# A change to a kernel

A Trainium2 kernel in raw Bass. Each change is traced through the code before it is run; then its result is given, and at the end why.

## The inputs

From the reference program:

~~~python
kernel_name = 'mk_gnn_resnorm_d4_gnn_r64_6b2bac'
~~~

The reference program's inputs, by name, type and shape:

~~~text
x: float32 [128, 768]
src: int32 [2048]
dst: int32 [2048]
edge_attr_32: float32 [2048, 32]
edge_type_3: int32 [2048]
node_type_6: int32 [128]
L0_gnn_W1: float32 [768, 6144]
L0_gnn_a_src1: float32 [8, 768]
L0_gnn_a_dst1: float32 [8, 768]
L0_gnn_b1: float32 [6144]
L0_gnn_W2: float32 [6144, 768]
L0_gnn_a_src2: float32 [1, 768]
L0_gnn_a_dst2: float32 [1, 768]
L0_gnn_b2: float32 [768]
L1_gnn_W_type: float32 [6, 768, 768]
L1_gnn_b_type: float32 [6, 768]
L1_gnn_msg_W1: float32 [1536, 768]
L1_gnn_msg_b1: float32 [768]
L1_gnn_msg_W2: float32 [768, 768]
L1_gnn_msg_b2: float32 [768]
L1_gnn_edge_W1: float32 [32, 192]
L1_gnn_edge_b1: float32 [192]
L1_gnn_edge_W2: float32 [192, 1]
L1_gnn_edge_b2: float32 [1]
L1_gnn_agg_W1: float32 [768, 768]
L1_gnn_agg_b1: float32 [768]
L1_gnn_agg_W2: float32 [768, 768]
L1_gnn_agg_b2: float32 [768]
L1_gnn_out_W: float32 [768, 768]
L1_gnn_out_b: float32 [768]
L1_gnn_ln_g: float32 [768]
L1_gnn_ln_b: float32 [768]
L2_gnn_W1: float32 [768, 2048]
L2_gnn_a1_src: float32 [4, 512]
L2_gnn_a1_dst: float32 [4, 512]
L2_gnn_b1: float32 [2048]
L2_gnn_W2: float32 [2048, 768]
L2_gnn_a2_src: float32 [1, 768]
L2_gnn_a2_dst: float32 [1, 768]
L2_gnn_b2: float32 [768]
L3_gnn_W1: float32 [3, 768, 768]
L3_gnn_q1: float32 [768, 4]
L3_gnn_k1: float32 [768, 4]
L3_gnn_b1: float32 [768]
L3_gnn_W2: float32 [3, 768, 768]
L3_gnn_q2: float32 [768, 1]
L3_gnn_k2: float32 [768, 1]
L3_gnn_b2: float32 [768]
~~~

## The kernel

This version passes the check below. Parts that the changes do not touch are left out, as marked.

~~~python
from contextlib import ExitStack
import concourse.bass as bass
from concourse import mybir
F32 = mybir.dt.float32
F32R = mybir.dt.float32r
BF16 = mybir.dt.bfloat16
F16 = mybir.dt.float16
I32 = mybir.dt.int32
U32 = mybir.dt.uint32
ALU = mybir.AluOpType
ACT = mybir.ActivationFunctionType
P = 128
D = 768
KT = D // P
HALF = D // 2
E = 2048
ET = E // P
EA = 32
H4 = D // 4
TYPES = 6
REL = 3
H0 = 8
H2 = 4
C2 = 512
H3 = 4
C3 = D // H3
SLOPE = 0.2
EPS = 1e-5
TINY = 1e-16
BIG = 1e30
RAW = 8
PIECED = 2
PARTS = 4
FIRST = 2
LAG = 2
CHUNK = 3 * D
NB = H0 * KT + H2 * (C2 // P) + 2 * KT
def build(nc, io, out):
    ctx = ExitStack()
    with ctx:
        def sb(name, shape, dt=F32):
            return ctx.enter_context(nc.sbuf_tensor(name, shape, dt))
        def ps(name):
            return ctx.enter_context(nc.psum_tensor(name, [P, 2, 512], F32))
        def sem(name):
            return ctx.enter_context(nc.semaphore(name))
        chunks = []
        def tiles(w):
            return w.rearrange("(k p) n -> p k n", p=P)
        def add(view):
            chunks.append(view)
            return len(chunks) - 1
# ... lines 53 to 81 left out
        L3W = {}
# ... lines 83 to 87 left out
        N = len(chunks)
        SPLIT = [(L0W1[FIRST, 0], h) for h in range(2)]
# ... lines 90 to 95 left out
        X = sb("X", [P, D])
# ... lines 97 to 99 left out
        G = sb("G", [P, 6, D])
        Hs = sb("Hs", [P, 2, D])
        tmp = sb("tmp", [P, 3, D])
        elT = sb("elT", [P, 3, D])
        bias = sb("bias", [P, 6, D])
        ident = sb("ident", [P, P])
        ones = sb("ones", [P, P])
        iota = sb("iota", [P, REL * P], I32)
        iota16 = sb("iota16", [P, REL * P], F16)
        iotap = sb("iotap", [P, 1], I32)
        cnt3 = sb("cnt3", [P, REL, P])
        far3 = sb("far3", [P, REL, P])
        cnt = sb("cnt", [P, P])
        far = sb("far", [P, P])
        att = sb("att", [P, 3, P])
        tyb = sb("tyb", [P, P], I32)
        biasT = sb("biasT", [P, NB])
        idx = sb("idx", [P, 3, ET], I32)
        idf = sb("idf", [P, 2, ET])
        tyo = sb("tyo", [TYPES, P])
        sewr = sb("sewr", [1, P])
        ew = sb("ew", [P, ET])
        ewhl = sb("ewhl", [P, ET, 2], F32R)
        sew = sb("sew", [P, 1])
        eb2 = sb("eb2", [P, 1])
        alph = sb("alph", [P, 2, 4])
        red = sb("red", [P, 2])
        low3 = sb("low3", [P, 2])
        inv3 = sb("inv3", [P, H3 + 1])
        qk = sb("qk", [P, KT, 8])
        qkn = sb("qkn", [P, 10, REL])
        st = sb("st", [P, 2, 6])
        mv = sb("mv", [P, 4])
        neghalf = sb("neghalf", [P, 1])
        pq = parts[:, 0:4 * D].rearrange("p (a b) -> p a b", a=4)
        el = parts[:, 4 * D:8 * D].rearrange("p (a b) -> p a b", a=4)
        oh = parts[:, 8 * D:8 * D + 2 * ET * P].rearrange("p (t j n) -> p t j n", t=ET, j=2)
        ohe = parts[:, 8 * D + 2 * ET * P:8 * D + 3 * ET * P].rearrange("p (t n) -> p t n", t=ET)
        whi = parts[:, 0:2 * CHUNK].rearrange("p (s k c) -> p s k c", s=PARTS, k=3)
        wlo = parts[:, 2 * CHUNK:4 * CHUNK].rearrange("p (s k c) -> p s k c", s=PARTS, k=3)
        xhi = parts[:, 4 * CHUNK:4 * CHUNK + D]
        xlo = parts[:, 4 * CHUNK + D:4 * CHUNK + 2 * D]
        ohk = bias[:, 0:4, :].rearrange("p a b -> p (a b)").bitcast(BF16).rearrange("p (t n) -> p t n", t=ET)
        ohd = bias[:, 4:6, :].rearrange("p a b -> p (a b)")[:, 0:ET * P // 2].bitcast(BF16).rearrange("p (t n) -> p t n", t=ET)
        eW1 = bias[:, 5, D - 2 * H4:D - H4]
        eW2 = bias[:, 5, D - H4:D]
        ejunk = bias[:, 5, 0:H4]
        ea = lay[:, 0, 0:ET * EA].rearrange("p (t c) -> p t c", t=ET)
        hid = G[:, 0:4, :].rearrange("p a b -> p (a b)").rearrange("p (t c) -> p t c", t=ET)
        bst = Hs[0:NB, 1, 0:P]
        bty = Hs[0:TYPES, 1, :]
        b2row = elT[0:1, 0, :]
        rows = G[:, :, :].rearrange("p a b -> p (a b)").bitcast(I32)
# ... lines 153 to 157 left out
        HP, AC, TP, SB = (ps(name) for name in ("HP", "AC", "TP", "SB"))
        def two(pair):
            return pair[:, :, 0:HALF]
        def ea_T(q):
            if q < 3:
                return lay[:, 1:3, :].rearrange("p a b -> p (a b)")[:, q * 512:(q + 1) * 512]
            return elT[:, 2, 0:512]
        def gather_pair(t):
            return (TP, HP, SB)[t % 3]
        def hidden_bank(n):
            return (TP if n < 6 else SB)[:, n % 2, :]
        def cols(buf):
            return buf.rearrange("p (h n) -> p h n", h=2)
        def half(buf, h):
            return buf[:, h * HALF:(h + 1) * HALF]
        def block_of(pair, c):
            return pair[:, c // 3, (c % 3) * P:(c % 3 + 1) * P]
        def three(ap):
            return ap.rearrange("p (k n) -> p k n", n=P)
# ... lines 177 to 179 left out
        def ev(name):
            if name not in made:
                made[name] = sem(name)
            return made[name]
        RN = REL * P
        def by_parity(buf, v):
            return buf[:, v % 2 * RN:(v % 2 + 1) * RN]
        def score3(v):
            return by_parity(Hs[:, 1, :], v)
        def weight3(v):
            return by_parity(tmp[:, 2, :], v)
        def weight3_T(v):
            return by_parity(Hs[:, 0, :], v)
        def bank3(v, j):
            return (SB, AC)[v % 2][:, j, 0:RN]
        G0, G0F, G2, G2F = 0, H0, H0 + 1, H0 + 1 + H2
        NG = G2F + 1
        FINALS = (G0F, G2F)
        def width(g):
            return C2 if G2 <= g < G2F else D
        def inner(g):
            return g if g <= G0F else g - 1
        def arow(g):
            return [G[:, 2 * (g % 3) + j, 0:width(g)] for j in range(2)]
        def hbuf(g):
            return Hs[:, g % 2, 0:width(g)]
        def dot_of(g, j):
            return alph[:, g % 2, j:j + 1]
        def hbank(g):
            return HP[:, g % 2, :]
        def elbuf(g):
            return elT[:, inner(g) % 3, 0:width(g)]
        def lag(g):
            return LAG if g < G0F else H2
        def shape_of(n):
            _, k, c = chunks[n].shape
            return k, c
        def w_of(n):
            k, c = shape_of(n)
            return raw[:, n % RAW, 0:k * c].rearrange("p (k c) -> p k c", k=k)
        def hi_of(k):
            return whi[:, k % PARTS, :, :]
        def lo_of(k):
            return wlo[:, k % PARTS, :, :]
        def half_of(k):
            n, h = SPLIT[k]
            return w_of(n)[:, :, h * HALF:(h + 1) * HALF]
        def chunk_part(n):
            return 0 if n in [L0W1[i, 0] for i in range(H0)] + [L3W[y, r, 0] for y in (1, 2) for r in range(REL)] else 1
        def first_halves(k):
            return sum(1 for n, h in SPLIT[:k + 1] if h == 0)
        block = ctx.enter_context(nc.Block())
        BIAS_SLOT = {"L0_gnn_b2": 0, "L1_gnn_msg_b1": 1, "L1_gnn_out_b": 3, "L1_gnn_ln_g": 2, "L1_gnn_ln_b": 4,
                     "L2_gnn_b2": 1, "L3_gnn_b2": 0, "L3_gnn_b1": 5}
        def bc(v):
            return v.partition_broadcast(P)
        def bias_of(name):
            return bias[:, BIAS_SLOT[name], :]
        @block.sync
        def _(sp):
            def chunk(n):
                if n < PIECED:
                    for j in range(3):
                        sp.dma_start(w_of(n)[:, j, :], chunks[n][:, j, :]).then_inc(raw_landed[n % RAW] if j == 2 else ev(f"piece{n}{j}"), 16)
                    return
                if n >= RAW:
                    sp.wait_ge(used, n - RAW + 1)
                sp.dma_start(w_of(n), chunks[n]).then_inc(raw_landed[n % RAW], 16)
            def load_bias(name):
                sp.dma_start(bias_of(name), bc(io[name])).then_inc(ev("ld_" + name), 16)
            def load_arow(g):
                if g < G0F:
                    a, b = io["L0_gnn_a_src1"][g], io["L0_gnn_a_dst1"][g]
                elif g == G0F:
                    a, b = io["L0_gnn_a_src2"][0], io["L0_gnn_a_dst2"][0]
                elif g < G2F:
                    a, b = io["L2_gnn_a1_src"][g - G2], io["L2_gnn_a1_dst"][g - G2]
                else:
                    a, b = io["L2_gnn_a2_src"][0], io["L2_gnn_a2_dst"][0]
                src, dst = arow(g)
                sp.dma_start(src, bc(a)).then_inc(ev(f"arow{g}"), 16)
                sp.dma_start(dst, bc(b)).then_inc(ev(f"arow{g}"), 16)
            def rows_of(name):
                return io[name].rearrange("(a n) -> a n", n=P)
# ... lines 264 to 333 left out
        def _(pe):
            def wait_chunk(n):
                pe.wait_ge(raw_landed[n % RAW], 16 * (n // RAW + 1))
            def dense(outs, left, n, kts, start, stop, mid=None, halves_out=None):
                k, c = shape_of(n)
                w = w_of(n)
                if n < PIECED:
                    for j, kt in enumerate(kts):
                        if j < 2:
                            pe.wait_ge(ev(f"piece{n}{j}"), 16)
                        else:
                            wait_chunk(n)
                        for o, (a, b) in outs:
                            last = pe.matmul(o, left(kt), w[:, j, a:b], start=start and j == 0, stop=stop and j == k - 1)
                    last.then_inc(used, 1)
                    return
                wait_chunk(n)
                for i, (o, (a, b)) in enumerate(outs):
                    for j, kt in enumerate(kts):
                        if i == len(outs) - 1 and j == k - 1 and mid:
                            mid()
                        last = pe.matmul(o, left(kt), w[:, j, a:b], start=start and j == 0, stop=stop and j == k - 1)
                    if halves_out and i == 0:
                        last.then_inc(ev(halves_out), 1)
                last.then_inc(used, 1)
# ... lines 359 to 372 left out
            def dense_split(pair, n):
                a = chunk_part(n)
                for h in range(2):
                    split_half(pair[:, h, 0:HALF], n, h, a == 0, a == 1)
            def keep_busy(n, bank):
                for _ in range(n):
                    pe.matmul(bank[:, 0:P], ones[:, :], ident[:, :], start=True, stop=True)
            def left_x(kt):
                return xT[:, kt * P:(kt + 1) * P]
            def halves(pair):
                return [(pair[:, h, 0:HALF], (h * HALF, (h + 1) * HALF)) for h in range(2)]
            def transpose_half(k, src, h):
                if k == 0:
                    pe.wait_ge(ev("ld_x"), 16)
                else:
                    pe.wait_ge(ev(f"ts_src{h}"), k)
                for j in range(3):
                    c = (3 * h + j) * P
                    last = pe.transpose(block_of(TP, 3 * h + j), src[:, c:c + P], ident[:, :])
                last.then_inc(ev("ts_out"), 1)
            def transposes(k, src):
                for h in range(2):
                    transpose_half(k, src, h)
            def xt_ready(k, h):
                pe.wait_ge(ev(f"xt{h}"), k + 1)
            def w1(g, a, n, k, mid=None):
                if a == 0 and g not in (G0, G2) and not (g == G2 + 1):
                    pe.wait_ge(ev("h_out"), inner(g) if g < G0F else inner(g) - 1)
                if g in (G0, G2):
                    xt_ready(k, a)
                o = halves(HP) if width(g) == D else [(hbank(g), (0, C2))]
                if (n, 0) in SPLIT:
                    if g == FIRST and a == 0:
                        pe.wait_ge(ev("x_lo"), 1)
                    dense_split(HP, n)
                    return
                dense(o, left_x, n, range(3 * a, 3 * a + 3), a == 0, a == 1, mid)
            def spread(g):
                pe.wait_ge(ev("asrc"), g + 1)
                if inner(g) > 0 or g in FINALS:
                    pe.wait_ge(ev("scored"), g)
                if g in FINALS:
                    for h in range(2):
                        last = pe.matmul(SB[:, 0, 0:P], dot_of(g, 2 * h).broadcast_to((P, P)), ident[:, :],
                                         start=h == 0, stop=h == 1)
                else:
                    last = pe.matmul(SB[:, 0, 0:P], dot_of(g, 0).broadcast_to((P, P)), ident[:, :], start=True, stop=True)
                last.then_inc(ev("spread"), 1)
            def turn(g):
                pe.wait_ge(ev("weights"), g + 1)
                if g == 0:
                    pe.wait_ge(ev("biasT"), 1)
                else:
                    pe.wait_ge(ev("turned_out"), g)
                pe.transpose(SB[:, 1, 0:P], wt, ident[:, :]).then_inc(ev("turned"), 1)
            def aggregate_T(g):
                pe.wait_ge(ev("turned_out"), g + 1)
                if inner(g) > 0:
                    pe.wait_ge(ev("z"), inner(g))
                for k in range(width(g) // P):
                    last = pe.matmul(block_of(TP, k), hbuf(g)[:, k * P:(k + 1) * P], wtT, start=True, stop=True)
                last.then_inc(ev("summed"), 1)
            def w2(g, a, n, first, final, mid=None):
                if a == 0 and g == 0:
                    pe.wait_ge(ev("cnt_out"), 1)
                if a == 0:
                    pe.wait_ge(ev("elu"), inner(g) + 1)
                k, _ = shape_of(n)
                def left(kt):
                    return elbuf(g)[:, kt * P:(kt + 1) * P]
                dense(halves(AC), left, n, range(k * a, k * a + k), first and a == 0, final and a == 1, mid,
                      "h2_half" if final and a == 1 else None)
            def gat_final(g):
                keep_busy(8, SB[:, 1, :])
                spread(g)
                gat_x(g)
                keep_busy(3, SB[:, 1, :])
                turn(g)
                gat_sum(g)
            def gat_sum(g):
                pe.wait_ge(ev("turned_out"), g + 1)
                pe.wait_ge(ev("final_out"), 2 if g == G0F else 4)
                for h in range(2):
                    pe.matmul(HP[:, h, 0:HALF], wtT, half(hbuf(g), h), start=False, stop=True)\
                      .then_inc(ev("summed_h"), 1)
            def gat_x(g):
                pe.wait_ge(ev("x_biased"), 1 if g == G0F else 2)
                pe.wait_ge(ev("h_out"), inner(g - 1) + 1)
                for h in range(2):
                    pe.matmul(HP[:, h, 0:HALF], ident[:, :], half(X[:, :], h), start=True, stop=False)
            def count_edges():
                pe.wait_ge(ev("onehots"), ET)
                for t in range(ET):
                    last = pe.matmul(AC[:, 0, 0:REL * P], ohd[:, t, :], ohk[:, t, :], start=t == 0, stop=t == ET - 1)
                last.then_inc(ev("counted"), 1)
            def edge_transposes(q):
                if q == 0:
                    pe.wait_ge(ev("ld_edge"), 16 * 5)
                    pe.wait_ge(ev("z"), H0)
                if q >= 2:
                    pe.wait_ge(ev("ea_out"), q - 1)
                for j in range(4):
                    last = pe.transpose(TP[0:EA, q % 2, j * P:(j + 1) * P], ea[:, 4 * q + j, :], ident[:, :])
                last.then_inc(ev("ea_T"), 1)
            def edge_hidden(n):
                if n < 2:
                    pe.wait_ge(ev("ea_out"), ET // 4 - 1 + n)
                    pe.wait_ge(ev("ea_ones"), 2)
                elif n < 6:
                    pe.wait_ge(ev("hid_out"), n - 1)
                for m in range(2):
                    e = (2 * n + m) % 4
                    last = pe.matmul(hidden_bank(n)[:, m * H4:(m + 1) * H4], ea_T(n // 2)[:, e * P:(e + 1) * P], eW1,
                                     start=True, stop=True)
                last.then_inc(ev("edge_hidden"), 1)
# ... lines 488 to 569 left out
            def left_h(kt):
                return hT[:, kt * P:(kt + 1) * P]
# ... lines 572 to 595 left out
            def scatter(s):
                pe.wait_ge(ev("r_hi"), s + 1)
                pe.wait_ge(ev("r_lo"), s + 1)
                for h in range(2):
                    for m in range(2):
                        last = pe.matmul(AC[:, h, 0:HALF], ohe[:, s, :], half(el[:, 2 * (s % 2) + m, :], h),
                                         start=s == 0 and m == 0, stop=s == ET - 1 and m == 1)
                last.then_inc(ev("scattered"), 1)
# ... lines 604 to 685 left out
            keep_busy(12, SB[:, 0, :])
            def product_chunk(pair, layer, r, a):
                if r == 0:
                    pe.wait_ge(ev("x_lo"), 2 * layer + a)
                dense_split(pair, L3W[layer, r, a])
            def last_product(mid):
                for h in range(2):
                    for a in range(2):
                        split_half(HP[:, h, 0:HALF], L3W[1, REL - 1, a], h, a == 0, a == 1)
                    if h == 0:
                        mid()
            def xr_T(r):
                pe.wait_ge(ev("xr_out"), r + 1)
                if r == 0:
                    pe.wait_ge(ev("x_lo"), 3)
                else:
                    pe.wait_ge(ev("xrT_out"), r)
                for k in range(KT):
                    last = pe.transpose(block_of(TP, k), G[:, r, k * P:(k + 1) * P], ident[:, :])
                last.then_inc(ev("xrT"), 1)
            def xr_scores(r):
                pe.wait_ge(ev("xrT_out"), r + 1)
                for k in range(KT):
                    last = pe.matmul(AC[:, 0, r * 8:(r + 1) * 8], G[:, 3, k * P:(k + 1) * P], qk[:, k, :],
                                     start=k == 0, stop=k == KT - 1)
                last.then_inc(ev("qk_dot"), 1)
            def spread3(v):
                pe.wait_ge(ev("qk_out"), 1 if v < H3 else 2)
                if v >= 2:
                    pe.wait_ge(ev("scored3"), v - 1)
                k = H3 + v if v < H3 else 9
                for r in range(REL):
                    last = pe.matmul(bank3(v, 0)[:, r * P:(r + 1) * P], qkn[:, k, r:r + 1].broadcast_to((P, P)), ident[:, :],
                                     start=True, stop=True)
                last.then_inc(ev("spread3"), 1)
            def turn3(v):
                pe.wait_ge(ev("weights3"), v + 1)
                if v >= 2:
                    pe.wait_ge(ev("turned3_out"), v - 1)
                for r in range(REL):
                    last = pe.transpose(bank3(v, 1)[:, r * P:(r + 1) * P], weight3(v)[:, r * P:(r + 1) * P], ident[:, :])
                last.then_inc(ev("turned3"), 1)
            def sum3(v):
                pe.wait_ge(ev("turned3_out"), v + 1)
                h, c = v // 2, (v % 2) * C3
                for r in range(REL):
                    last = pe.matmul(HP[:, h, c:c + C3], weight3_T(v)[:, r * P:(r + 1) * P],
                                     G[:, r, v * C3:(v + 1) * C3], start=r == 0, stop=r == REL - 1)
                last.then_inc(ev("summed3"), 1)
# ... lines 735 to 741 left out
            xr_scores(0)
            pe.wait_ge(ev("xr_out"), 1)
            last_product(lambda: xr_T(1))
            xr_scores(1)
            keep_busy(2, SB[:, 1, :])
            pe.wait_ge(ev("xrT_out"), 2)
            for h in range(2):
                pe.wait_ge(ev("xr_out"), REL + h)
                for k in range(3 * h, 3 * h + 3):
                    last = pe.transpose(block_of(TP, k), G[:, 2, k * P:(k + 1) * P], ident[:, :])
                last.then_inc(ev("xrT"), 1)
            keep_busy(4, SB[:, 1, :])
            for h in range(2):
                pe.wait_ge(ev("xrT_out"), REL + h)
                for k in range(3 * h, 3 * h + 3):
                    last = pe.matmul(AC[:, 0, 16:24], G[:, 3, k * P:(k + 1) * P], qk[:, k, :], start=k == 0, stop=k == KT - 1)
            last.then_inc(ev("qk_dot"), 1)
            keep_busy(4, SB[:, 1, :])
            for v in range(3):
                spread3(v)
            keep_busy(5, TP[:, 0, :])
            turn3(0)
            spread3(3)
            for v in range(1, H3):
                turn3(v)
                sum3(v - 1)
            keep_busy(3, SB[:, 0, :])
            sum3(H3 - 1)
            keep_busy(8, SB[:, 0, :])
            transposes(5, tmp[:, 0, :])
            for r in range(REL - 1):
                for a in range(2):
                    product_chunk((HP, SB)[r], 2, r, a)
            pe.wait_ge(ev("xr_out"), REL + 2)
            for a in range(2):
                xt_ready(4, a)
                dense(halves(HP), left_x, L3W[2, 2, a], range(3 * a, 3 * a + 3), a == 0, a == 1, None, "xr_half" if a else None)
            keep_busy(12, AC[:, 1, :])
            spread3(H3)
            keep_busy(14, AC[:, 1, :])
            turn3(H3)
            keep_busy(4, AC[:, 1, :])
            pe.wait_ge(ev("turned3_out"), H3 + 1)
            for h in range(2):
                for r in range(REL):
                    last = pe.matmul(HP[:, h, 0:HALF], weight3_T(H3)[:, r * P:(r + 1) * P],
                                     half(G[:, r, :], h), start=r == 0, stop=r == REL - 1)
                last.then_inc(ev("summed_h"), 1)
        @block.scalar
        def _(act):
            def xt_half(k, h, dest=xT):
                act.wait_ge(ev("ts_out"), 2 * k + h + 1)
                act.activation(half(dest, h), TP[:, h, 0:HALF], ACT.Copy).then_inc(ev(f"xt{h}"), 1)
            def hi(n, h):
                k = SPLIT.index((n, h))
                act.wait_ge(raw_landed[n % RAW], 16 * (n // RAW + 1))
                if k >= PARTS:
                    if SPLIT[k - PARTS][1] == 0:
                        act.wait_ge(ev("first_half"), first_halves(k - PARTS))
                    else:
                        act.wait_ge(used, SPLIT[k - PARTS][0] + 1)
                act.activation(hi_of(k), half_of(k), ACT.Copy).then_inc(ev("hi_made"), 1)
            def x_hi(k):
                for h in range(2):
                    act.wait_ge(ev("ts_out"), 2 * k + h + 1)
                    act.activation(half(xhi, h), TP[:, h, 0:HALF], ACT.Copy).then_inc(ev("x_hi"), 1)
            def expo(g):
                act.wait_ge(ev("lowest"), g + 1)
                act.activation(wt, sc, ACT.Exp, bias=red[:, 0:1], scale=-1.0).then_inc(ev("exped"), 1)
            def turned_out(g):
                act.wait_ge(ev("turned"), g + 1)
                if g:
                    if g in FINALS or g - 1 not in FINALS:
                        act.wait_ge(ev("summed"), inner(g) if g not in FINALS else inner(g - 1) + 1)
                    else:
                        act.wait_ge(ev("summed_h"), 2)
                act.activation(wtT, SB[:, 1, 0:P], ACT.Copy).then_inc(ev("turned_out"), 1)
            def h_out(g, n):
                act.wait_ge(used, n + 1)
                if g == 1:
                    act.wait_ge(ev("bst"), 1)
                if g in (G2, G2 + 1):
                    act.wait_ge(ev("typed_half"), 1)
                    act.wait_ge(ev("summed_h"), 2)
                elif inner(g) >= 2:
                    act.wait_ge(ev("summed"), inner(g) - 1)
                o, i = (cols(hbuf(g)), two(HP)) if width(g) == D else (hbuf(g), hbank(g))
                act.activation(o, i, ACT.Copy).then_inc(ev("h_out"), 1)
            def final_out(g, n):
                f = 0 if g == G0F else 1
                act.wait_ge(ev("summed"), inner(g - 1) + 1)
                for h in range(2):
                    if h == 0:
                        act.wait_ge(ev("h2_half"), f + 1)
                    else:
                        act.wait_ge(used, n + 1)
                    act.activation(half(hbuf(g), h), AC[:, h, 0:HALF], ACT.Copy).then_inc(ev("final_out"), 1)
            def elu_exp(g):
                act.wait_ge(ev("zmin"), inner(g) + 1)
                c = width(g)
                act.activation(tmp[:, 1, 0:c], tmp[:, 1, 0:c], ACT.Exp).then_inc(ev("elu_exp"), 1)
            def ea_out(q):
                act.wait_ge(ev("ea_T"), q + 1)
                act.activation(ea_T(q)[0:EA, :], TP[0:EA, q % 2, :], ACT.Copy).then_inc(ev("ea_out"), 1)
            def hid_out(n):
                act.wait_ge(ev("edge_hidden"), n + 1)
                if n == 0:
                    act.wait_ge(ev("dots"), H0)
                act.activation(hid[:, 2 * n:2 * n + 2, :], hidden_bank(n)[:, 0:2 * H4].rearrange("p (t c) -> p t c", t=2), ACT.Relu)\
                   .then_inc(ev("hid_out"), 1)
            def edge_weights():
                act.wait_ge(ev("ew_dot"), 1)
                act.wait_ge(ev("eb2_neg"), 1)
                act.activation(ew[:, :], ew[:, :], ACT.Exp, bias=eb2[:, 0:1], scale=-1.0).then_inc(ev("ew_exp"), 1)
            for j, name in enumerate(("dst", "src", "edge_type_3")):
                act.dma_start(idx[:, j, :], io[name].rearrange("(p t) -> p t", t=ET)).then_inc(ev("ld_idx"), 16)
            def hi_chunk(n):
                for h in range(2):
                    hi(n, h)
            xt_half(0, 0)
            act.wait_ge(ev("xt1"), 1)
            act.wait_ge(ev("xt0"), 1)
            act.activation(xhi, xT[:, :], ACT.Copy).then_inc(ev("x_hi"), 1)
            h_out(0, L0W1[0, 1])
            act.wait_ge(ev("bst"), 1)
            act.activation(biasT[:, :], SB[:, 1, 0:NB], ACT.Copy).then_inc(ev("biasT"), 1)
            expo(0)
            turned_out(0)
# ... lines 870 to 911 left out
            act.wait_ge(ev("ew_done"), 1)
            act.activation(ewhl[:, :, 0], ew[:, :], ACT.Copy).then_inc(ev("ew_hi"), 1)
            act.wait_ge(ev("sew_row"), 1)
            act.activation(sewr[:, :], TP[0:1, 0, 0:P], ACT.Copy).then_inc(ev("sew_row_out"), 1)
            act.wait_ge(ev("typed_half"), 1)
            act.activation(half(hT, 0), AC[:, 0, 0:HALF], ACT.Copy).then_inc(ev("hT"), 1)
            act.wait_ge(used, L1T[TYPES - 1, 1] + 1)
            act.activation(half(hT, 1), AC[:, 1, 0:HALF], ACT.Copy).then_inc(ev("hT"), 1)
            act.wait_ge(used, L1M[1] + 1)
            act.activation(cols(pq[:, 0, :]), two(HP), ACT.Copy).then_inc(ev("pq_hi"), 1)
            for h in range(2):
                act.wait_ge(ev("q_sum"), h + 1)
                act.activation(half(pq[:, 2, :], h), half(tmp[:, 2, :], h), ACT.Copy).then_inc(ev("pq_hi"), 1)
            for t in range(ET):
                act.wait_ge(ev("gathered"), t + 1)
# ... lines 927 to 931 left out
                if t >= 2:
                    act.wait_ge(ev("scattered"), t - 1)
                act.activation(el[:, 2 * (t % 2), :], tmp[:, t % 2, :], ACT.Copy).then_inc(ev("r_hi"), 1)
            act.wait_ge(ev("scattered"), ET)
            act.wait_ge(ev("r_lo"), ET)
            act.activation(half(tmp[:, 0, :], 0), AC[:, 0, 0:HALF], ACT.Copy).then_inc(ev("ts_src0"), 1)
            xt_half(2, 0, xm[0])
            for h in range(2):
                if h == 0:
                    act.wait_ge(ev("product0"), 1)
                else:
                    act.wait_ge(used, L1D["msg_W2", 1] + 1)
                act.activation(half(xm[1], h), SB[:, h, 0:HALF], ACT.Copy).then_inc(ev("chain0"), 1)
            for h in range(2):
                if h == 0:
# ... lines 947 to 973 left out
            def xrT_out(r):
                act.wait_ge(ev("xrT"), r + 1)
                if r:
                    act.wait_ge(ev("qk_dot"), r)
                act.activation(cols(G[:, 3, :]), two(TP), ACT.Copy).then_inc(ev("xrT_out"), 1)
            def exp3(v):
                act.wait_ge(ev("lowest3"), v + 1)
                if v >= 2:
                    act.wait_ge(ev("turned3"), v - 1)
                act.activation(weight3(v), score3(v), ACT.Exp, bias=low3[:, v % 2:v % 2 + 1], scale=-1.0).then_inc(ev("exped3"), 1)
            def turned3_out(v):
                act.wait_ge(ev("turned3"), v + 1)
                if v >= 2:
                    act.wait_ge(ev("summed3"), v - 1)
                act.activation(weight3_T(v), bank3(v, 1), ACT.Copy).then_inc(ev("turned3_out"), 1)
            x_hi(4)
            for a in range(2):
                for h in range(2):
                    hi(L3W[1, 1, a], h)
            for r in range(REL - 1):
                act.wait_ge(used, L3W[1, r, 1] + 1)
                if r == 0:
                    act.wait_ge(ev("dots"), NG)
                act.activation(cols(G[:, r, :]), two((HP, SB)[r]), ACT.Copy).then_inc(ev("xr_out"), 1)
                if r == 0:
                    xrT_out(0)
# ... lines 1000 to 1004 left out
            for h in range(2):
                if h == 0:
                    act.wait_ge(ev("first_half"), first_halves(SPLIT.index((L3W[1, 2, 1], 0))))
                else:
                    act.wait_ge(used, L3W[1, 2, 1] + 1)
                act.activation(half(G[:, 2, :], h), HP[:, h, 0:HALF], ACT.Copy).then_inc(ev("xr_out"), 1)
                if h == 0:
                    xrT_out(1)
            for h in range(2):
                act.wait_ge(ev("xrT"), REL + h)
                if h == 0:
                    act.wait_ge(ev("qk_dot"), 2)
                act.activation(half(G[:, 3, :], h), TP[:, h, 0:HALF], ACT.Copy).then_inc(ev("xrT_out"), 1)
            exp3(0)
            exp3(1)
            for v in range(H3):
                turned3_out(v)
                if v + 2 < H3:
                    exp3(v + 2)
                if v < H3 - 1:
                    hi(L3W[2, 0, v // 2], v % 2)
            hi(L3W[2, 0, 1], 1)
            for h in range(2):
                act.wait_ge(ev("zmin3"), h + 1)
                act.activation(half(tmp[:, 1, :], h), half(tmp[:, 1, :], h), ACT.Exp).then_inc(ev("elu_exp3"), 1)
            x_hi(5)
            for h in range(2):
                act.wait_ge(ev("x_lo"), 4 + h)
                act.activation(half(xT[:, :], h), TP[:, h, 0:HALF], ACT.Copy).then_inc(ev(f"xt{h}"), 1)
            for a in range(2):
                for h in range(2):
                    hi(L3W[2, 1, a], h)
            for r in range(REL):
                if r < REL - 1:
                    act.wait_ge(used, L3W[2, r, 1] + 1)
                    act.activation(cols(G[:, r, :]), two((HP, SB)[r % 2]), ACT.Copy).then_inc(ev("xr_out"), 1)
                    continue
                for h in range(2):
                    if h == 0:
                        act.wait_ge(ev("xr_half"), 1)
                    else:
                        act.wait_ge(used, L3W[2, r, 1] + 1)
                    act.activation(half(G[:, r, :], h), (HP, SB)[r % 2][:, h, 0:HALF], ACT.Copy).then_inc(ev("xr_out"), 1)
            exp3(H3)
            turned3_out(H3)
        @block.vector
        def _(dve):
            count = {}
            def done(ins, name, by=1):
                count[name] = count.get(name, 0) + by
                ins.then_inc(ev(name), by)
                dve.wait_ge(ev(name), count[name])
            def step(ins):
                done(ins, "vector_step")
            def lo(n, h):
                k = SPLIT.index((n, h))
                dve.wait_ge(ev("hi_made"), k + 1)
                dve.tensor_tensor(lo_of(k), half_of(k), hi_of(k).bitcast(F32), ALU.subtract).then_inc(ev("lo_made"), 1)
            def x_lo(k):
                for h in range(2):
                    dve.wait_ge(ev("x_hi"), 2 * k - 7 + h + 1)
                    dve.tensor_tensor(half(xlo, h), TP[:, h, 0:HALF], half(xhi, h).bitcast(F32), ALU.subtract).then_inc(ev("x_lo"), 1)
            def dots(g):
                dve.wait_ge(ev(f"arow{g}"), 32)
                c = width(g)
                if g in FINALS:
                    for h in range(2):
                        dve.wait_ge(ev("final_out"), (2 if g == G2F else 0) + h + 1)
                        for j in range(2):
# ... lines 1074 to 1086 left out
            def scores(g):
                dve.wait_ge(ev("spread"), g + 1)
                done(dve.tensor_scalar(sc, SB[:, 0, 0:P], -1.0, dot_of(g, 1), ALU.mult, ALU.subtract), "scored")
                step(dve.scalar_tensor_tensor(sc, sc, SLOPE, sc, ALU.mult, ALU.min))
                done(dve.tensor_tensor_reduce(sc, sc, far[:, :], 1.0, 3e38, ALU.add, ALU.min, red[:, 0:1]), "lowest")
            def weights(g):
                dve.wait_ge(ev("exped"), g + 1)
                total = dve.tensor_tensor_reduce(wt, wt, cnt[:, :], 1.0, 0.0, ALU.mult, ALU.add, red[:, 1:2])
                step(total)
                if g >= G2:
                    step(dve.tensor_scalar(red[:, 1:2], red[:, 1:2], TINY, None, ALU.add))
                step(dve.reciprocal(red[:, 1:2], red[:, 1:2]))
                done(dve.tensor_scalar(wt, wt, red[:, 1:2], None, ALU.mult), "weights")
# ... lines 1100 to 1115 left out
            def elu_end(g):
                dve.wait_ge(ev("elu_exp"), inner(g) + 1)
                if inner(g) >= 3:
                    prior = L0W2[g - 3, 1] if g < G0F else (L0W2[inner(g) - 3, 1] if inner(g) - 3 < H0 else L2W2[0, 1])
                    dve.wait_ge(used, prior + 1)
                c = width(g)
                done(dve.scalar_tensor_tensor(elbuf(g), tmp[:, 1, 0:c], -1.0, tmp[:, 0, 0:c], ALU.add, ALU.max), "elu")
            def stats_half(h, src, bank=None):
                dve.bn_stats(st[:, h, :], half(src, h) if bank is None else bank).then_inc(ev("vector_step"), 1)
                count["vector_step"] += 1
            def stats_end(k):
                dve.wait_ge(ev("vector_step"), count["vector_step"])
                step(dve.bn_aggr(mv[:, 0:2], st[:, :, :].rearrange("p a b -> p (a b)")))
                done(dve.tensor_scalar(mv[:, 2:3], mv[:, 1:2], EPS, None, ALU.add), "variance")
                dve.wait_ge(ev("rstd"), k + 1)
            def norm_x(k, last=False, summed=False):
                stats_end(k)
                for h in range(2):
                    src = HP[:, h, 0:HALF] if summed else half(X[:, :], h)
                    ins = dve.tensor_scalar(half(X[:, :], h), src, mv[:, 0:1], mv[:, 3:4], ALU.subtract, ALU.mult)
                    done(ins, "normed" if last else f"ts_src{h}")
            def sum_stats(f):
                for h in range(2):
                    dve.wait_ge(ev("summed_h"), 2 * f + h + 1)
                    stats_half(h, None, HP[:, h, 0:HALF])
            def xt_half(k, dest=xT):
                dve.wait_ge(ev("ts_out"), 2 * k + 2)
                dve.tensor_copy(half(dest, 1), TP[:, 1, 0:HALF]).then_inc(ev("xt1"), 1)
            def add_bias(name, k):
                dve.wait_ge(ev("ld_" + name), 16)
                dve.wait_ge(ev("ts_out"), 2 * k + 2)
                done(dve.tensor_tensor(X[:, :], X[:, :], bias_of(name), ALU.add), "x_biased")
            def residual(f, inv):
                for h in range(2):
                    dve.wait_ge(ev("summed_h"), 2 * f + h + 1)
                    step(dve.scalar_tensor_tensor(half(X[:, :], h), HP[:, h, 0:HALF], inv, half(X[:, :], h), ALU.mult, ALU.add))
                    stats_half(h, X[:, :])
            def edge_counts():
                dve.wait_ge(ev("counted"), 1)
                done(dve.tensor_copy(cnt3[:, :, :].rearrange("p r n -> p (r n)"), AC[:, 0, 0:REL * P]), "cnt_out")
                step(dve.tensor_tensor(cnt[:, :], ident[:, :], cnt3[:, 0, :], ALU.add))
                for r in range(1, REL):
                    step(dve.tensor_tensor(cnt[:, :], cnt[:, :], cnt3[:, r, :], ALU.add))
                step(dve.tensor_scalar(far[:, :], cnt[:, :], 0.5, BIG, ALU.is_lt, ALU.mult))
            def edge_logits():
                dve.wait_ge(ev("hid_out"), ET // 2)
                for t in range(ET):
                    ins = dve.tensor_tensor_reduce(ejunk, hid[:, t, :], eW2, 1.0, 0.0, ALU.mult, ALU.add, ew[:, t:t + 1])
                    if t == ET - 1:
                        done(ins, "ew_dot")
                    else:
                        step(ins)
            def edge_weights():
                dve.wait_ge(ev("ew_exp"), 1)
                step(dve.tensor_scalar(ew[:, :], ew[:, :], 1.0, None, ALU.add))
                done(dve.reciprocal(ew[:, :], ew[:, :]), "ew_done")
            def by_rel(buf):
                return buf.rearrange("p (r n) -> p r n", r=REL)
            def scores3(v):
                dve.wait_ge(ev("spread3"), v + 1)
                s, q = score3(v), v if v < H3 else 8
                done(dve.scalar_tensor_tensor(by_rel(s), by_rel(bank3(v, 0)), -1.0,
                                              qkn[:, q, :].unsqueeze(2).broadcast_to((P, REL, P)), ALU.mult, ALU.subtract), "scored3")
                step(dve.scalar_tensor_tensor(s, s, SLOPE, s, ALU.mult, ALU.min))
                done(dve.tensor_tensor_reduce(s, s, far3[:, :, :].rearrange("p r n -> p (r n)"), 1.0, 3e38, ALU.add, ALU.min,
                                              low3[:, v % 2:v % 2 + 1]), "lowest3")
            def weights3(v):
                dve.wait_ge(ev("exped3"), v + 1)
                w, total = weight3(v), inv3[:, v:v + 1]
                done(dve.tensor_tensor_reduce(w, w, cnt3[:, :, :].rearrange("p r n -> p (r n)"), 1.0, 0.0, ALU.mult, ALU.add,
                                              total), "weights3")
            def inverses(v0, v1):
                total = inv3[:, v0:v1]
                step(dve.tensor_scalar(total, total, TINY, None, ALU.add))
                step(dve.reciprocal(total, total))
# ... lines 1191 to 1199 left out
            def lo_chunk(n):
                for h in range(2):
                    lo(n, h)
# ... lines 1203 to 1246 left out
            def masked(t, h):
                if t == 0:
                    dve.wait_ge(ev("ts_out"), 2 + h + 1)
                    x = TP[:, h, 0:HALF]
                else:
                    x = half(xT[:, :], h)
                dve.scalar_tensor_tensor(three(half(xm[t % 2], h)), tyb[:, :].unsqueeze(1).broadcast_to((P, 3, P)), float(t),
                                         three(x), ALU.is_equal, ALU.mult).then_inc(ev("xm"), 1)
            def edge_onehots(t):
                for j in range(2):
                    ins = dve.tensor_scalar(oh[:, t:t + 4, j, :], rowT[j][:, t:t + 4, :], iotap[:, 0:1], None, ALU.is_equal)
                ins.then_inc(ev("oh_made"), 4)
# ... lines 1259 to 1265 left out
            for t in range(ET):
                dve.tensor_scalar(ohe[:, t, :], iota[:, 0:P], idf[:, 0, t:t + 1], None, ALU.is_equal).then_inc(ev("ohe_made"), 1)
            edge_weights()
            dve.wait_ge(ev("ew_hi"), 1)
            dve.tensor_tensor(ewhl[:, :, 1], ew[:, :], ewhl[:, :, 0].bitcast(F32), ALU.subtract).then_inc(ev("ew_split"), 1)
            for t in range(2, TYPES):
                dve.wait_ge(used, L1T[t - 2, 1] + 1)
# ... lines 1273 to 1285 left out
            dve.wait_ge(ev("pq_hi"), 1)
            dve.tensor_tensor(cols(pq[:, 1, :]), two(HP), cols(pq[:, 0, :].bitcast(F32)), ALU.subtract).then_inc(ev("pq_lo"), 1)
            dve.wait_ge(ev("ld_L1_gnn_msg_b1"), 16)
            for h in range(2):
# ... lines 1290 to 1370 left out
            done(dve.tensor_copy(qkn[:, 0:8, :], AC[:, 0, 0:REL * 8].rearrange("p (r c) -> p c r", r=REL)), "qk_out")
# ... lines 1372 to 1375 left out
                weights3(v)
            inverses(0, H3)
            dve.wait_ge(ev("ld_L3_gnn_b1"), 16)
            for h in range(2):
                for v in (2 * h, 2 * h + 1):
                    dve.wait_ge(ev("summed3"), 2 * h + 2)
                    c = v % 2 * C3
                    step(dve.scalar_tensor_tensor(tmp[:, 0, v * C3:(v + 1) * C3], HP[:, h, c:c + C3], inv3[:, v:v + 1],
                                                  bias[:, BIAS_SLOT["L3_gnn_b1"], v * C3:(v + 1) * C3], ALU.mult, ALU.add))
                done(dve.tensor_scalar(half(tmp[:, 1, :], h), half(tmp[:, 0, :], h), 0.0, None, ALU.min), "zmin3")
                if h == 0:
                    lo(L3W[2, 0, 0], 0)
            for h in range(2):
                dve.wait_ge(ev("elu_exp3"), h + 1)
                done(dve.scalar_tensor_tensor(half(tmp[:, 0, :], h), half(tmp[:, 1, :], h), -1.0, half(tmp[:, 0, :], h),
                                              ALU.add, ALU.max), f"ts_src{h}")
            x_lo(5)
            lo(L3W[2, 0, 0], 1)
            for h in range(2):
                lo(L3W[2, 0, 1], h)
            for a in range(2):
                for h in range(2):
                    lo(L3W[2, 1, a], h)
            dve.wait_ge(ev("ld_qk2"), 32)
            for r in range(REL):
                if r < REL - 1:
                    dve.wait_ge(ev("xr_out"), REL + r + 2)
                    for j in range(2):
                        step(dve.tensor_tensor_reduce(Hs[:, 1, :], G[:, r, :], G[:, 4 + j, :], 1.0, 0.0, ALU.mult, ALU.add,
                                                      qkn[:, 8 + j, r:r + 1]))
                    continue
                for h in range(2):
                    dve.wait_ge(ev("xr_out"), REL + r + 2 + h)
                    for j in range(2):
                        step(dve.tensor_tensor_reduce(half(Hs[:, 1, :], h), half(G[:, r, :], h), half(G[:, 4 + j, :], h), 1.0, 0.0,
                                                      ALU.mult, ALU.add, alph[:, 0, 2 * h + j:2 * h + j + 1]))
                done(dve.tensor_tensor(qkn[:, 8:10, r], alph[:, 0, 0:2], alph[:, 0, 2:4], ALU.add), "qk_out")
            scores3(H3)
            weights3(H3)
            inverses(H3, H3 + 1)
            residual(2, inv3[:, H3:H3 + 1])
            norm_x(4, last=True)
        @block.gpsimd
        def _(pool):
            def power(k):
                pool.wait_ge(ev("variance"), k + 1)
                pool.tensor_tensor(mv[:, 3:4], mv[:, 2:3], neghalf[:, :], ALU.pow).then_inc(ev("rstd"), 1)
            pool.memset(ident[:, :], 0.0).then_inc(ev("pool_step"), 1)
            pool.memset(ones[:, :], 1.0).then_inc(ev("consts"), 1)
            pool.iota(iota[:, :], pattern=[[1, REL * P]], base=0, channel_multiplier=0).then_inc(ev("consts"), 1)
            pool.iota(iotap[:, :], pattern=[[0, 1]], base=0, channel_multiplier=1).then_inc(ev("consts"), 1)
            pool.memset(neghalf[:, :], -0.5).then_inc(ev("consts"), 1)
            pool.wait_ge(ev("pool_step"), 1)
            pool.affine_select(out=ident[:, :], in_=ident[:, :], compare_op=ALU.not_equal, fill=1.0, base=0,
                               pattern=[[-1, P]], channel_multiplier=1).then_inc(ev("consts"), 1)
            pool.memset(eW1, 0.0).then_inc(ev("edge_zeros"), 1)
            pool.memset(lay[:, 1:3, :], 0.0).then_inc(ev("ea_zeros"), 1)
            pool.wait_ge(ev("ea_zeros"), 1)
            pool.memset(lay[EA:EA + 1, 1:3, :], 1.0).then_inc(ev("ea_ones"), 1)
            pool.wait_ge(used, L0W2[5, 1] + 1)
            pool.memset(elT[EA:EA + 1, 2, 0:512], 1.0).then_inc(ev("ea_ones"), 1)
            for k in range(5):
                power(k)
INPUTS = ["x", "src", "dst", "edge_attr_32", "edge_type_3", "node_type_6",
          "L0_gnn_W1", "L0_gnn_a_src1", "L0_gnn_a_dst1", "L0_gnn_b1", "L0_gnn_W2", "L0_gnn_a_src2", "L0_gnn_a_dst2", "L0_gnn_b2",
# ... lines 1441 to 1445 left out
def kernel(**inputs):
# ... lines 1447 to 1451 left out
    for name in INPUTS:
        a = np.ascontiguousarray(inputs[name])
        arrays[name + "_dram"] = a
        io[name] = nc.dram_tensor(name + "_dram", a.shape, mybir.dt.from_np(a.dtype), kind="ExternalInput").ap()
    out = nc.dram_tensor("out_dram", (P, D), F32, kind="ExternalOutput").ap()
# ... lines 1457 to 1460 left out
~~~

## The check

Each version is built for the chip and then run in the instruction-level simulator with its race detector on. The run must end, and the outputs must be finite and agree with the reference within bounds. A version can fail by a data race, a semaphore race, a deadlock, NaN or inf, wrong values, a read of memory that it has not written, or a refusal by the build. The simulator fills memory that was never written with NaN and refuses most reads of bytes that still belong to an earlier tile. The race detector takes semaphore waits and drains, with what follows from them, as order. Queue order serves between TensorE's matmuls and transposes, except in the row-tile case below; on another engine it does not order a compute instruction's write after an earlier compute instruction's read, whatever the distance. It also counts as data races, when nothing orders them, two engines on one PSUM bank and 32-partition quadrant, reads included; two matmuls from different row tiles of one tiling mode into one bank and quadrant; and two Pool instructions in which different Q7 cores both read or both write the same 16 partitions, the cores being counted from each operand's start partition. A wait on an engine's compute instruction covers its earlier compute instructions. Most reads of SBUF or PSUM bytes last written under another tensor's name are refused, padding included.

## Change 1, to the kernel above

~~~diff
--- before.py
+++ after.py
@@ -125,6 +125,7 @@
         alph = sb("alph", [P, 2, 4])
         red = sb("red", [P, 2])
         low3 = sb("low3", [P, 2])
+        run3 = sb("run3", [P, 8])
         inv3 = sb("inv3", [P, H3 + 1])
         qk = sb("qk", [P, KT, 8])
         qkn = sb("qkn", [P, 10, REL])
@@ -772,21 +773,40 @@
             for r in range(REL - 1):
                 for a in range(2):
                     product_chunk((HP, SB)[r], 2, r, a)
+            def spread2(r0, r1, bank, n):
+                pe.wait_ge(ev("qk_out"), n)
+                for r in range(r0, r1):
+                    last = pe.matmul(bank[:, (r - r0) * P:(r - r0 + 1) * P], qkn[:, 9, r:r + 1].broadcast_to((P, P)), ident[:, :],
+                                     start=True, stop=True)
+                last.then_inc(ev("spread2"), 1)
+            def turn2(r0, r1, bank, n):
+                pe.wait_ge(ev("weights2"), n)
+                for r in range(r0, r1):
+                    last = pe.transpose(bank[:, (r - r0) * P:(r - r0 + 1) * P], weight3(H3)[:, r * P:(r + 1) * P], ident[:, :])
+                last.then_inc(ev("turned2"), 1)
+            def sum2(r0, r1, pair, h, n):
+                pe.wait_ge(ev("turned2_out"), n)
+                for r in range(r0, r1):
+                    last = pe.matmul(pair[:, h, 0:HALF], weight3_T(H3)[:, r * P:(r + 1) * P], half(G[:, r, :], h),
+                                     start=r == r0, stop=r == r1 - 1)
+                last.then_inc(ev("early_sum" if r0 == 0 else "summed_h"), 1)
             pe.wait_ge(ev("xr_out"), REL + 2)
-            for a in range(2):
-                xt_ready(4, a)
-                dense(halves(HP), left_x, L3W[2, 2, a], range(3 * a, 3 * a + 3), a == 0, a == 1, None, "xr_half" if a else None)
-            keep_busy(12, AC[:, 1, :])
-            spread3(H3)
-            keep_busy(14, AC[:, 1, :])
-            turn3(H3)
-            keep_busy(4, AC[:, 1, :])
-            pe.wait_ge(ev("turned3_out"), H3 + 1)
-            for h in range(2):
-                for r in range(REL):
-                    last = pe.matmul(HP[:, h, 0:HALF], weight3_T(H3)[:, r * P:(r + 1) * P],
-                                     half(G[:, r, :], h), start=r == 0, stop=r == REL - 1)
-                last.then_inc(ev("summed_h"), 1)
+            xt_ready(4, 0)
+            dense(halves(HP), left_x, L3W[2, 2, 0], range(0, 3), True, False)
+            spread2(0, 2, AC[:, 0, :], 2)
+            xt_ready(4, 1)
+            dense(halves(HP), left_x, L3W[2, 2, 1], range(3, 6), False, True, None, "xr_half")
+            turn2(0, 2, AC[:, 1, :], 1)
+            keep_busy(2, SB[:, 1, :])
+            sum2(0, 2, TP, 0, 1)
+            spread2(2, 3, SB[:, 0, :], 3)
+            sum2(0, 2, TP, 1, 1)
+            keep_busy(5, SB[:, 1, :])
+            turn2(2, 3, SB[:, 1, :], 2)
+            keep_busy(2, AC[:, 1, :])
+            pe.wait_ge(ev("xr_out"), REL + 5)
+            for h in range(2):
+                sum2(2, 3, HP, h, 2)
         @block.scalar
         def _(act):
             def xt_half(k, h, dest=xT):
@@ -1039,14 +1059,23 @@
                     act.wait_ge(used, L3W[2, r, 1] + 1)
                     act.activation(cols(G[:, r, :]), two((HP, SB)[r % 2]), ACT.Copy).then_inc(ev("xr_out"), 1)
                     continue
+                act.wait_ge(ev("lowest2"), 1)
+                act.activation(weight3(H3)[:, 0:2 * P], score3(H3)[:, 0:2 * P], ACT.Exp, bias=run3[:, 0:1], scale=-1.0)\
+                   .then_inc(ev("exped2"), 1)
                 for h in range(2):
                     if h == 0:
                         act.wait_ge(ev("xr_half"), 1)
                     else:
                         act.wait_ge(used, L3W[2, r, 1] + 1)
                     act.activation(half(G[:, r, :], h), (HP, SB)[r % 2][:, h, 0:HALF], ACT.Copy).then_inc(ev("xr_out"), 1)
-            exp3(H3)
-            turned3_out(H3)
+            act.wait_ge(ev("turned2"), 1)
+            act.activation(weight3_T(H3)[:, 0:2 * P], AC[:, 1, 0:2 * P], ACT.Copy).then_inc(ev("turned2_out"), 1)
+            act.wait_ge(ev("lowest2"), 2)
+            act.activation(weight3(H3)[:, 2 * P:RN], score3(H3)[:, 2 * P:RN], ACT.Exp, bias=run3[:, 3:4], scale=-1.0)\
+               .then_inc(ev("exped2"), 1)
+            act.activation(run3[:, 5:6], run3[:, 0:1], ACT.Exp, bias=run3[:, 3:4], scale=-1.0).then_inc(ev("rescale"), 1)
+            act.wait_ge(ev("turned2"), 2)
+            act.activation(weight3_T(H3)[:, 2 * P:RN], SB[:, 1, 0:P], ACT.Copy).then_inc(ev("turned2_out"), 1)
         @block.vector
         def _(dve):
             count = {}
@@ -1397,23 +1426,49 @@
                 for h in range(2):
                     lo(L3W[2, 1, a], h)
             dve.wait_ge(ev("ld_qk2"), 32)
-            for r in range(REL):
-                if r < REL - 1:
-                    dve.wait_ge(ev("xr_out"), REL + r + 2)
-                    for j in range(2):
-                        step(dve.tensor_tensor_reduce(Hs[:, 1, :], G[:, r, :], G[:, 4 + j, :], 1.0, 0.0, ALU.mult, ALU.add,
-                                                      qkn[:, 8 + j, r:r + 1]))
-                    continue
-                for h in range(2):
-                    dve.wait_ge(ev("xr_out"), REL + r + 2 + h)
-                    for j in range(2):
-                        step(dve.tensor_tensor_reduce(half(Hs[:, 1, :], h), half(G[:, r, :], h), half(G[:, 4 + j, :], h), 1.0, 0.0,
-                                                      ALU.mult, ALU.add, alph[:, 0, 2 * h + j:2 * h + j + 1]))
-                done(dve.tensor_tensor(qkn[:, 8:10, r], alph[:, 0, 0:2], alph[:, 0, 2:4], ALU.add), "qk_out")
-            scores3(H3)
-            weights3(H3)
-            inverses(H3, H3 + 1)
-            residual(2, inv3[:, H3:H3 + 1])
+            junk3 = tmp[:, 0, :]
+            for r in range(REL - 1):
+                dve.wait_ge(ev("xr_out"), REL + r + 2)
+                for j in range(2):
+                    ins = dve.tensor_tensor_reduce(junk3, G[:, r, :], G[:, 4 + j, :], 1.0, 0.0, ALU.mult, ALU.add, qkn[:, 8 + j, r:r + 1])
+                    if r and j:
+                        done(ins, "qk_out")
+                    else:
+                        step(ins)
+            low, total, late, lowest, late_total, scale, inv, early_scale = (run3[:, i:i + 1] for i in range(8))
+            def scores2(n, r0, r1, bank, low):
+                dve.wait_ge(ev("spread2"), n)
+                s = score3(H3)[:, r0 * P:r1 * P]
+                step(dve.scalar_tensor_tensor(s.rearrange("p (r n) -> p r n", n=P), bank[:, 0:(r1 - r0) * P].rearrange("p (r n) -> p r n", n=P),
+                                              -1.0, qkn[:, 8, r0:r1].unsqueeze(2).broadcast_to((P, r1 - r0, P)), ALU.mult, ALU.subtract))
+                step(dve.scalar_tensor_tensor(s, s, SLOPE, s, ALU.mult, ALU.min))
+                return dve.tensor_tensor_reduce(s, s, far3[:, r0:r1, :].rearrange("p r n -> p (r n)"), 1.0, 3e38, ALU.add, ALU.min, low)
+            def weights2(n, r0, r1, total):
+                dve.wait_ge(ev("exped2"), n)
+                w = weight3(H3)[:, r0 * P:r1 * P]
+                done(dve.tensor_tensor_reduce(w, w, cnt3[:, r0:r1, :].rearrange("p r n -> p (r n)"), 1.0, 0.0, ALU.mult, ALU.add, total),
+                     "weights2")
+            done(scores2(1, 0, 2, AC[:, 0, :], low), "lowest2")
+            weights2(1, 0, 2, total)
+            r = REL - 1
+            for h in range(2):
+                dve.wait_ge(ev("xr_out"), REL + r + 2 + h)
+                for j in range(2):
+                    step(dve.tensor_tensor_reduce(half(junk3, h), half(G[:, r, :], h), half(G[:, 4 + j, :], h), 1.0, 0.0,
+                                                  ALU.mult, ALU.add, alph[:, 0, 2 * h + j:2 * h + j + 1]))
+            done(dve.tensor_tensor(qkn[:, 8:10, r], alph[:, 0, 0:2], alph[:, 0, 2:4], ALU.add), "qk_out")
+            step(scores2(2, 2, 3, SB[:, 0, :], late))
+            done(dve.tensor_tensor(lowest, low, late, ALU.min), "lowest2")
+            weights2(2, 2, 3, late_total)
+            dve.wait_ge(ev("rescale"), 1)
+            step(dve.scalar_tensor_tensor(total, total, scale, late_total, ALU.mult, ALU.add))
+            step(dve.tensor_scalar(total, total, TINY, None, ALU.add))
+            step(dve.reciprocal(inv, total))
+            step(dve.tensor_tensor(early_scale, scale, inv, ALU.mult))
+            for h in range(2):
+                dve.wait_ge(ev("early_sum"), h + 1)
+                step(dve.scalar_tensor_tensor(half(X[:, :], h), TP[:, h, 0:HALF], early_scale, half(X[:, :], h), ALU.mult, ALU.add))
+            residual(2, inv)
             norm_x(4, last=True)
         @block.gpsimd
         def _(pool):
~~~

### Trace

1. The diff, hunk by hunk.
   - SBUF: `run3` [P, 8] F32 is new, 32 bytes a partition.
   - PE: helpers `spread2`, `turn2` and `sum2` are new. The dense product of `L3W[2,2,0]` and `L3W[2,2,1]` is unrolled, with work between the chunks on AC, TP, SB and HP. The new semaphores that PE increments are `spread2`, `turned2` and `early_sum`. `summed_h` is kept, and `spread3(H3)`, `turn3(H3)` and their waits go.
   - ACT: an exp of relations 0-1 comes before the last `xr_out` pair, then two transposed-weight copies, an exp of relation 2 and the `rescale` exp. `exp3(H3)` and `turned3_out(H3)` go.
   - DVE: the junk output moves from `Hs[:,1,:]` to `tmp[:,0,:]`. `scores2` and `weights2` run twice, followed by the merge through `run3` and an extra add from TP into X before `residual(2, inv)`.

2. `run3` space. The printed small tensors, G, Hs, tmp, elT, bias and X come to about 76.3 KB. The visible use of `parts` needs 49,152 bytes, and `raw` is about 8 x 9,216 = 73,728. The declarations of `raw`, `parts` and `lay` are left out, so the exact total cannot be formed. The growth is 32 bytes.

3. First writers of the `run3` columns.
   - 0 `low`: `scores2(1)`. 1 `total`: `weights2(1)`. 2 `late`: `scores2(2)`. 3 `lowest`: the min. 4 `late_total`: `weights2(2)`. 5 `scale`: ACT. 6 `inv`: the reciprocal. 7 `early_scale`: the product.
   - ACT reads column 0 after `lowest2` 1 and column 3 after `lowest2` 2. DVE reads column 5 after `rescale` 1. No column is read before its write.

4. `qk_out` counts. The earlier `done(... "qk_out")` gives 1. In the new loop, r=1, j=1 gives 2, and r=2 gives 3. PE waits for 2 and 3. The r=0 writes went through `step`, whose wait precedes the r=1 instructions, so `qkn[:,9,0:2]` is complete at 2. The strided write `qkn[:,8:10,2]` touches elements 26 and 29, around the PE read of 27 and 28. It also comes after DVE's wait `spread2` >= 1, so it is ordered.

5. `xr_out` counts. Layer 1 gives 1+1+2 = 4. Layer 2 gives 5, 6, then 7 and 8. DVE waits `REL+r+2` = 5, 6 and then 7, 8. PE waits 5 before rewriting HP and `REL+5` = 8 before the final HP sums. Does `sum2(0,2,TP,...)` read `G[:,1]` before value 6 is known to PE? It waits `turned2_out` 1, which follows `turned2` 1, `weights2` 1, `spread2` 1 and `qk_out` 2, after DVE's wait for 6. Ordered.

6. Deadlock walk.
   - PE: chunk 0; `spread2` 1 needs `qk_out` 2, which needs `xr_out` 6, from products already issued.
   - DVE reaches `lowest2` 1. ACT, after `xr_out` 6, waits exactly that and gives `exped2` 1. PE runs the second chunk in the meantime and gives `xr_half`.
   - DVE gives `weights2` 1, PE `turned2` 1. ACT does both HP copies (7, 8), then waits `turned2` 1 and gives `turned2_out` 1.
   - DVE takes 7 and 8 and gives `qk_out` 3. PE sums TP half 0 and gives `spread2` 2. DVE gives `lowest2` 2, ACT `exped2` 2 and `rescale`, DVE `weights2` 2, PE `turned2` 2, ACT `turned2_out` 2, and PE the final sums.
   - No cycle shows. The `ld_qk2` load's own waits are left out. Its DVE wait stands where it stood.

7. AC banks. `spread2(0,2)` writes AC bank 0, whose last readers were DVE's layer-3 score and `qkn` copies, finished before `qk_out` 2. `turn2(0,2)` writes AC bank 1, last read by `turned3_out(3)`; PE passed `turned3_out` 4 in `sum3(3)`. DVE's read of bank 0 ends before PE's write of bank 1, which waits for `weights2` 1, and the Trainium skill (PSUM) makes a collision a matter of the same bank and quadrant. `keep_busy(2, AC[:, 1, :])` follows PE's wait `turned2_out` 1, after ACT's read of that bank.

8. SB banks. Product r=1 filled SB and ACT read it for `xr_out` 6. `keep_busy(2, SB[:,1,:])` follows the wait `weights2` 1, which implies 6. `spread2(2,3)` writes bank 0, while `keep_busy(5)` and `turn2(2,3)` use bank 1. DVE reads only bank 0 and ACT reads bank 1 after `turned2` 2. PE then goes to AC bank 1 and HP, so no bank is shared.

9. TP and HP. Could `sum2(0,2,TP,h,1)` overwrite TP while `x_lo(5)` or ACT's xT copy reads it? `product_chunk` waits `x_lo` 4 and 5, and `xt_ready(4, a)` waits `xt0` and `xt1` at 5. Both readers are done. DVE reads TP bank 0 after `early_sum` 1 while PE may write bank 1: different banks. HP gets relation 2 only, with start and stop both true, after `xr_out` 8. `residual(2)` waits `summed_h` 5 and 6: four earlier plus these two.

10. Accumulation groups. The HP group stays open between the chunks while `spread2` starts groups in AC bank 0. By the Trainium skill (PSUM), `first_mm` clears only its own bank, so HP's partial sum survives. The unrolled `dense` calls carry the start and stop values of the old loop, and "xr_half" lands in `halves_out`.

11. Removed ACT waits. `exp3(4)` waited `turned3` 3 and `turned3_out(4)` waited `summed3` 3.
    - The new exp writes `tmp[:,2,0:256]`, last read by `turn3(2)`. ACT waited `turned3` 4 in `turned3_out(3)`.
    - The new copy writes `Hs[:,0,0:256]`, last read by `sum3(2)`. ACT later waited `used` on layer-2 products, which PE issued after `sum3(3)`; a wait on an engine's compute instruction covers its earlier compute instructions. Relation 2's parts, columns 256 to 384, close by the same two waits.

12. The new junk buffer. `tmp[:,0,:]` was last read by PE's `transposes(5, tmp[:, 0, :])`. DVE's `x_lo(5)` waited `x_hi` 4 and 5, each behind `ts_out` 11 and 12. That precedes the first junk write. Successive junk writes are separated by the waits in `step` or `done`. ACT's exp reads `Hs[:,1,...]`, which the junk no longer overlaps.

13. Score buffer. `scores2` writes `Hs[:,1,0:256]`, then 256 to 384, last read by `exp3(2)`. DVE waited `exped3` 3 in the per-v `weights3` calls; that loop header is left out, but the call is printed. Between the passes ACT reads 0 to 256 while DVE writes 256 to 384: disjoint.

14. Arithmetic. Early weights are exp(low - s), late ones exp(lowest - s), and `scale` = exp(lowest - low), at most 1. `total*scale + late_total` is the full sum. `TP*scale*inv + HP*inv` is the full normalised sum. If no early edge exists, low is about 1e30, its counts are 0 and the scale is exp(-1e30) = 0: zero times zero, finite. If no late edge exists, the late exponential is 0. If neither exists, scale is 1, TINY keeps the reciprocal finite and the sums are 0. `weights2` multiplies by `cnt3` before the transpose, as the old path did.

15. Operands. `scores2` has one PSUM tensor input and one SBUF input, inside VectorE's limit of one from PSUM. The `early_scale` add likewise reads TP and X. PE reads SBUF, and no Pool instruction changed. The r=1 slices `bank[:, 0:P]` and `qkn[:,8,2:3]` broadcast to (P,1,P), matching. ACT takes [P,1] biases and writes SBUF.

16. Extra X update. Each half goes through `step`, so `residual` reads a finished half. `stats_half` still increments `vector_step` with its counter, and `stats_end` waits on the total.

17. Weighing. Counts, banks, buffer reuse and the split softmax all close. The riskiest new access is the TP write by `sum2(0, 2, TP, ...)`, closed by `product_chunk`'s `x_lo` wait and `xt_ready(4, a)`. Next is the loss of the `summed3` wait, closed by ACT's `used` waits. What remains is the left-out lines and the unformed space total. The forecast is a pass.

Verdict before the run: it passes the check (chance of passing: 88 in 100).

### Result

The version passed the check. It also gave the right result on a Trainium2 chip.

## Why change 1 passed

A near version deadlocked:

~~~text
DeadlockException: Deadlock detected!
simulate(): machine quiescent with 25 timeline(s) still parked — deadlock:
  core 0 I-2174: parked on SemWait { wait: SyncWait { sync_type: semaphore, id: 213, ant_name: Some("qk_out"), wait_mode: sem_ge_imm, wait_value: Some(3), wait_reg: None }, receive_overhead_ns: 29 }
  core 0 I-2705: parked on SemWait { wait: SyncWait { sync_type: semaphore, id: 242, ant_name: Some("lowest2"), wait_mode: sem_ge_imm, wait_value: Some(1), wait_reg: None }, receive_overhead_ns: 8 }
[cut]
~~~

From that version to this one:

~~~diff
--- before.py
+++ after.py
@@ -794,5 +794,5 @@
             xt_ready(4, 0)
             dense(halves(HP), left_x, L3W[2, 2, 0], range(0, 3), True, False)
-            spread2(0, 2, AC[:, 0, :], 3)
+            spread2(0, 2, AC[:, 0, :], 2)
             xt_ready(4, 1)
             dense(halves(HP), left_x, L3W[2, 2, 1], range(3, 6), False, True, None, "xr_half")
@@ -800,5 +800,5 @@
             keep_busy(2, SB[:, 1, :])
             sum2(0, 2, TP, 0, 1)
-            spread2(2, 3, SB[:, 0, :], 4)
+            spread2(2, 3, SB[:, 0, :], 3)
             sum2(0, 2, TP, 1, 1)
             keep_busy(5, SB[:, 1, :])
~~~

The easiest place to break is the `qk_out` count that `spread2` waits for. The code makes three increments: one in `done(dve.tensor_copy(qkn[:, 0:8, :], ...), "qk_out")`, a second from `if r and j: done(ins, "qk_out")` at r=1, j=1, and a third after relation 2's halves. The early spread reads only `qkn[:, 9, 0:2]`, complete at 2, and `spread2(0, 2, AC[:, 0, :], 2)` asks for exactly that.

The near version asked for 3. The third increment comes after `weights2(1, 0, 2, total)`, whose path needs `spread2` 1, `lowest2` 1 and `exped2` 1. So PE waited for DVE, and DVE waited for PE. The message shows the `qk_out` 3 wait (I-2174, likely PE) and the `lowest2` 1 wait (I-2705, likely ACT, before its exp). DVE's own park on `spread2` falls in the cut part, so it is likely. The second line's 4 would exceed the three increments and hang by itself; not run alone.

The deciding rule comes from the code: a wait value must be reachable by increments that do not themselves depend on the waiting instruction or on what follows it on its engine. The other risks close too: TP is rewritten only after `x_lo` 5 and `xt_ready(4, a)`, and where DVE and PE may overlap they use different banks.

The trace in hindsight. The forecast was right. Steps 4 and 6 decided it: the counts 1, 2, 3 and the walk from `spread2` to `lowest2`. Three statements are false. Step 1 places work on AC, TP, SB and HP between the two chunks, but only `spread2(0, 2, AC[:, 0, :], 2)` stands between them; the rest follows the second chunk. Step 15 calls `bank[:, 0:P]` and `qkn[:,8,2:3]` the r=1 slices; they belong to relation 2, in a pass one relation wide. Step 13: "Between the passes ACT reads 0 to 256 while DVE writes 256 to 384". `weights2(1, ...)` waits `exped2` 1, so ACT's read has ended before DVE writes columns 256 to 384.

The pass settles the space total left open in step 2 and the unprinted waits behind `ld_qk2` in step 6. Step 13 also leaned on a left-out loop header for the `weights3` calls. The chip gave the right result, as a separate run.

To carry over. When a phase is split so that its early part feeds work before the late part, recount each shared semaphore at every increment and check that the early wait's value is reached before any increment that depends on the waiting instruction.
